# A change to a kernel

A Trainium2 kernel in raw Bass. Each change is traced through the code before it is run; then its result is given, and at the end why.

## The inputs

From the reference program:

~~~python
kernel_name = 'mk_conv_attn_hybrid_d2_conv_nchw128_6d66e5'
~~~

The reference program's inputs, by name, type and shape:

~~~text
x: float32 [8, 128, 56, 56]
L0_conv_offset_w: float32 [18, 128, 3, 3]
L0_conv_offset_b: float32 [18]
L0_conv_conv_w: float32 [128, 128, 3, 3]
L1_attn_Wq: float32 [128, 128]
L1_attn_Wk: float32 [128, 128]
L1_attn_Wv: float32 [128, 128]
L1_ffn_gate_w: float32 [64, 128]
L1_ffn_gate_b: float32 [64]
L1_ffn_weight1: float32 [64, 129, 512]
L1_ffn_weight2: float32 [64, 513, 128]
~~~

## The kernel

This version passes the check below. Parts that the changes do not touch are left out, as marked.

~~~python
from contextlib import ExitStack
import numpy as np
import concourse.bass as bass
from concourse import mybir
F32 = mybir.dt.float32
I32 = mybir.dt.int32
U32 = mybir.dt.uint32
ALU = mybir.AluOpType
ACT = mybir.ActivationFunctionType
AXX = mybir.AxisListType.X
P = 128
B, C, H, W = 8, 128, 56, 56
N = H * W
TILES = -(-N // P)
NP = TILES * P
LAST = N - (TILES - 1) * P
ALL = B * TILES
HP = H + 2
TAPS = 9
E = 64
TOP = 8
# ... lines 22 to 24 left out
CHUNK = 512
PER = CHUNK // P
# ... lines 27 to 33 left out
XW = 64
BLOCK = 2 * XW
PLANE = HP * BLOCK
RING = 5
# ... lines 38 to 42 left out
SLOTS = 32
T1_GROUPS = 4
LAG_S, LAG_V, LAG_T = 6, 7, 8
EXPERTS, WSLOTS = 4, 4
WHALF = EXPERTS * HID
NEG = -3.0e38
# ... lines 49 to 54 stand in the diff
    (1, "E", "vals", -1, 6), (1, "M", "query", -1, 6),
    (2, "L", "turn_xf", -1, 4),
    (3, "E", "logit", -1, 4), (3, "F", "gstat", 1, 0),
    (4, "L", "keys", 0, 0),
    (5, "E", "vals", 0, 0), (5, "M", "chunk", 1, 0), (5, "L", "query", 0, 0),
# ... lines 60 to 80 left out
SHARES = [(k, min(2 * CHUNK, N - k)) for k in range(0, N, 2 * CHUNK)]
# ... lines 82 to 91 left out
def misc_order():
    order = [("gstat", 0, 0)]
# ... lines 94 to 97 left out
    for step in range(END):
# ... lines 99 to 106 left out
    return sum((u[0] in MISC_BY_DVE) == mine for u in MISC_ORDER[:MISC_AT[use] + 1])
MISC_COUNT = {u: misc_count(u) for u in MISC_ORDER}
def chunks_of(i):
    total = (i + 1) * P
    return [(k, min(CHUNK, total - k)) for k in range(0, total, CHUNK)]
def chunks_in(t):
    return len(chunks_of(t % TILES)) if 0 <= t < ALL else 0
# ... lines 114 to 119 stand in the diff
    return [(b + 1, n)] if b + 1 < B and 0 <= n < ROW_GROUPS else []
def inner_rounds(step):
    return range(1, max(chunks_in(step - LAG_V), chunks_in(step - LAG_S) - 2, 2))
def ring_order():
    order = [("gstat", 0, 0)]
    for what, n in FIRST_ORDER:
# ... lines 126 to 131 stand in the diff
        order += misc_at(step, "E")
        order += [("rows", *k) for k in rows_of(step)]
# ... lines 134 to 144 stand in the diff
RING_AT = {u: k for k, u in enumerate(RING_ORDER)}
assert len(RING_AT) == len(RING_ORDER)
def slot(b, i):
    return ((GPI * b + i // PER) * PER + i % PER) % SLOTS
# ... lines 149 to 164 left out
        self.after, self.sem, self.n = after, sem, 0
# ... lines 166 to 169 left out
def hybrid_kernel(nc, x_cm, x_tok, off_w, off_b, conv_w, wq, wk, wv, gate_w, gate_b, w1, w2,
# ... lines 171 to 176 left out
    with ExitStack() as ctx:
# ... lines 178 to 182 left out
        ident = ctx.enter_context(nc.sbuf_tensor("ident", [P, P], F32))
# ... lines 184 to 193 left out
    r, at = k % WSLOTS, slice(k * EXPERTS, (k + 1) * EXPERTS)
# ... lines 195 to 200 left out
def first_part(nc, x_cm, x_tok, off_w, off_b, conv_w, wq, wk, wv, gate_w, gate_b, w1, w2, base, b1_t, b2, pooled, ident, shared, w_in,
               c_base, c_ident, c_mask, c_group, c_sel, pair_table, t2_dram, pm_dram, rz_dram):
    with ExitStack() as ctx:
        def sb(name, shape, dt=F32):
            return ctx.enter_context(nc.sbuf_tensor(name, shape, dt))
        def psum(name):
            return ctx.enter_context(nc.psum_tensor(name, [P, 512], F32))
# ... lines 208 to 213 stand in the diff
        offw_t = sb("offw_t", [P, TAPS, OFF_COLS])
        sel = sb("sel", [P, 18])
# ... lines 216 to 218 left out
        gate_t = sb("gate_t", [P, E])
        xpad = shared[:, 0:HP * XW]
# ... lines 221 to 230 stand in the diff
        g_cols = TAPS * 2 * C
        g = [shared[:, 2 * WHALF + r * g_cols:2 * WHALF + (r + 1) * g_cols].rearrange("p (n c) -> p n c", n=TAPS)
# ... lines 233 to 235 left out
        t1 = sb("t1", [P, T1_GROUPS * PER, C])
        bn_a, mv_a = sb("bn_a", [P, 6]), sb("mv_a", [P, T1_GROUPS * PER, 2])
# ... lines 238 to 259 stand in the diff
        pm_tok = middle[:, 0:TILES * E].rearrange("p (t e) -> p t e", e=E)
        qf, qi, tmp, fx1, eq, om, a = (
# ... lines 262 to 267 left out
        first_image = keys[:, 0:N]
        zero = prob[0:XW, 0:C]
# ... lines 270 to 276 stand in the diff
        x_in = sem("x_in")
# ... lines 278 to 283 left out
        stats_done, affine_done, normalised, indexed = (
            sem("stats_done"), sem("affine_done"), sem("normalised"), sem("indexed"))
        indexed_early = sem("indexed_early")
        rows_tp, rows_ev = sem("rows_tp"), sem("rows_ev")
# ... lines 288 to 293 stand in the diff
        replaced, lexp_done, rz_done, chosen = sem("replaced"), sem("lexp_done"), sem("rz_done"), sem("chosen")
        dve_link = sem("dve_link")
        def filled(after, use):
# ... lines 297 to 305 stand in the diff
            at = slot(b, k0 // P) * P
            return keys[:, at:at + w]
        block = ctx.enter_context(nc.Block())
        @block.sync
        def _(sp):
# ... lines 311 to 320 left out
            for dst, src in ((ident[:], c_ident), (raw_off, off_w.rearrange("o c a k -> o (c a k)")),
                             (group[:], c_group)):
                sp.dma_start(dst, src).then_inc(const_in, 16)
# ... lines 324 to 331 stand in the diff
            for r in range(2):
                for y, j in ((0, 0), (HP - 2, 1), (HP - 1, 0), (HP - 1, 1)):
                    sp.dma_start(cells[r][y * XW:(y + 1) * XW, j], zero).then_inc(border_in, 16)
            def load_tokens(k):
# ... lines 336 to 341 left out
                at, row = k % T1_GROUPS * PER, b * N + gr * CHUNK
# ... lines 343 to 345 left out
                else:
                    sp.dma_start(t1[0:LAST, at, :], x_tok[row:row + LAST]).then_inc(xt_in[k % T1_GROUPS], 16)
# ... lines 348 to 353 left out
            for step in range(END):
                b, s = image_of(step)
                t = step - LAG_T
                if 0 <= t < ALL:
                    tb, i = image_of(t)
# ... lines 359 to 375 left out
                if 0 <= b - 1 < B:
                    if s == LCHOSEN[-1] + 1:
# ... lines 378 to 380 left out
                        sp.dma_start(rz_dram[b - 1], rz[:]).then_inc(rz_out, 16)
# ... lines 382 to 402 left out
        def _(pool):
            after = Waits(pool)
            pool.memset(xpad[:], 0.0).then_inc(zeroed, 1)
            pool.memset(prob[:, 0:C], 0.0).then_inc(zeroed, 1)
            pool.memset(offw_t[:], 0.0).then_inc(zeroed, 1)
# ... lines 408 to 413 stand in the diff
                if t < TURN:
                    after(indexed_early, 1)
                else:
                    after(indexed, b + 1)
# ... lines 418 to 426 left out
        def _(act):
            after = Waits(act)
            def normalise(k, part):
# ... lines 430 to 432 left out
                given = first_image.rearrange("p (y x) -> p y x", x=W)[:, y0:y1, :] if k == 0 else inner
                act.activation(inner, given, ACT.Identity, bias=nb[:, 0:1], scale=rs[:, 0:1]).then_inc(normalised, 1)
            def scale_first(t, p):
# ... lines 436 to 441 left out
                for n in range(3 * p, 3 * p + 3):
                    first = g[t % RING][:, n, 0:C]
                    last = act.activation(first, first, ACT.Copy, scale=wa[:, b % 2, i * TAPS + n:i * TAPS + n + 1])
                last.then_inc(scaled, 1)
            def keep_samples(t, p):
                after(smp_tp, PIECES * t + p + 1)
                act.activation(smp_t[p][:], ring_bank(("smp", t, p))[:, 0:3 * P], ACT.Copy).then_inc(smp_ev, 1)
            def keep_rows(k, n):
# ... lines 450 to 452 left out
                act.activation(rows_out[at % 2][:], ring_bank(("rows", k, n))[:].rearrange("p (i c) -> p i c", c=C),
                               ACT.Copy).then_inc(rows_ev, 1)
            def keep_prob(t, c):
                w = chunks_of(t % TILES)[c][1]
                q = CHUNKS_BEFORE[t] + c
# ... lines 458 to 463 stand in the diff
                    return
                filled(after, use)
                if what == "chunk":
                    last = act.activation(offs[:, n % 2 * OFF_W:(n % 2 + 1) * OFF_W], ring_bank(use)[:, 0:OFF_W], ACT.Copy)
                elif what == "keys":
                    w = group_size(n) * P
                    after(scored, CHUNKS_BEFORE[max(b if n else b - 1, 0) * TILES])
# ... lines 471 to 477 stand in the diff
                    if k >= 2:
                        pb, pg = divmod(k - 2, GPI)
                        after(scored, CHUNKS_BEFORE[pb * TILES + pg * PER + group_size(pg)])
                    last = act.activation(qt[k % 2][:, 0:w], ring_bank(use)[:, 0:w], ACT.Copy)
                elif what == "turn_xf":
                    w = group_size(n) * P
                    last = act.activation(xf_t[:, 0:w], ring_bank(use)[:, 0:w], ACT.Copy)
                elif what == "logit":
                    w = min(CHUNK, N - n * CHUNK)
                    after(pm_out, 16 * b)
                    last = act.activation(logit[:, n * CHUNK:n * CHUNK + w], ring_bank(use)[0:E, 0:w], ACT.Identity,
                                          bias=gate_bias[:, 0:1])
# ... lines 490 to 500 left out
            act.activation(offw_t[:, :, 0:18], bank_r[3][:, 0:TAPS * 18].rearrange("p (t k) -> p t k", k=18),
                           ACT.Copy).then_inc(setup_ev, 1)
            for part in range(PARTS):
                normalise(0, part)
            for what, n in FIRST_ORDER:
                if what == "rows":
                    keep_rows(0, n)
                elif what == "setup":
                    after(setup_mm, 2)
                    for r in range(2):
                        act.activation(convw_t[:, 4 * r:4 * r + 4, :], ring_bank(("setup", 0, r))[:].rearrange("p (t o) -> p t o", o=P),
                                       ACT.Copy).then_inc(setup_ev, 1)
                    act.activation(convw_t[:, 8, :], ring_bank(("setup", 0, 2))[:, 0:P], ACT.Copy).then_inc(setup_ev, 1)
                    act.activation(wv_t[:], ring_bank(("setup", 0, 2))[:, P:2 * P], ACT.Copy).then_inc(setup_ev, 1)
                    act.activation(wqk[:], ring_bank(("setup", 0, 2))[:, 2 * P:3 * P], ACT.Copy, scale=SCALE).then_inc(setup_ev, 1)
                    act.activation(gate_t[:], ring_bank(("setup", 0, 2))[:, 3 * P:3 * P + E], ACT.Copy).then_inc(setup_ev, 1)
# ... lines 517 to 520 left out
            for step in range(END):
                b, s = image_of(step)
                v = step - LAG_V
                samples_first = step < ALL and chunks_in(step - LAG_S) == 1
                if samples_first:
                    for p in range(PIECES):
                        keep_samples(step, p)
# ... lines 528 to 540 stand in the diff
                    keep_rows(k, n)
                for use in misc_at(step, "F"):
                    keep_misc(use)
                if 0 <= b - 1 < B:
                    for k, (at, w) in enumerate(SHARES):
                        if s == LEXP[k]:
                            after(replaced, b)
# ... lines 548 to 565 stand in the diff
                    if early and pieces:
                        scale_first(step + 1, pieces.pop(0))
                    if c >= 2 and parts:
                        normalise(b + 1, parts.pop(0))
# ... lines 570 to 576 left out
        def _(dve):
            after = Waits(dve)
            link = Link(after, dve_link)
# ... lines 580 to 652 left out
            def index_rows(k, tiles):
# ... lines 654 to 657 left out
                dve.scalar_tensor_tensor(table_of(idx, k, tiles), qy, float(BLOCK), d, ALU.mult, ALU.add)\
                   .then_inc(indexed_early if tiles == EARLY_TILES else indexed, 1)
# ... lines 660 to 665 left out
            def add_second(t, p):
# ... lines 667 to 670 left out
                for n in range(3 * p, 3 * p + 3):
                    first = g[t % RING][:, n, 0:C]
                    last = dve.scalar_tensor_tensor(first, g[t % RING][:, n, C:],
                                                    wb[:, b % 2, i * TAPS + n:i * TAPS + n + 1], first,
                                                    ALU.mult, ALU.add)
                last.then_inc(sampled, 1)
            def keep_scores(t, c):
# ... lines 678 to 686 stand in the diff
                    return
                filled(after, use)
                if what == "gstat":
                    last = dve.tensor_copy(gstat[:, 0:2], ring_bank(use)[:, 0:2])
                elif what == "turn":
# ... lines 692 to 711 left out
            for p in range(PIECES):
                add_second(0, p)
# ... lines 714 to 725 stand in the diff
                    after(t2_done, t + 1)
                    link(dve.bn_stats(bn_b[:], t2[k % 2][:, j, :]))
                    dve.bn_aggr(mv_b[:, k % 2 * PER + j, :], bn_b[:]).then_inc(stats_b, 1)
                for c in range(min(chunks_in(ts), 3)):
                    keep_scores(ts, c)
                n = step - 1
                if 0 <= n < ALL and (n % TILES % PER == PER - 1 or n % TILES == TILES - 1):
                    nb_, i = image_of(n)
# ... lines 734 to 743 stand in the diff
                    m, k = i % PER + 1, GPI * tb + i // PER
                    at, first = k % 2 * PER, slot(tb, i - m + 1)
                    after(stats_b, t + 1)
                    if tb >= 1 and i >= PER:
                        filled(after, ("pooled", tb - 1, 0))
                    elif tb >= 2:
                        filled(after, ("pooled", tb - 2, 0))
                    y = rsqrt(mv_b[:, at:at + m, 1], m)
                    for j in range(m):
                        dve.tensor_scalar(xf[:, first + j, :], t2[k % 2][:, j, :], mv_b[:, at + j, 0:1], y[:, j:j + 1],
# ... lines 754 to 759 stand in the diff
                    after(xt_in[k % T1_GROUPS], 16 * (k // T1_GROUPS + 1))
                    dve.tensor_tensor(row, ring_bank(("conv", step, 0))[:, 0:P], row, ALU.add).then_inc(t1_done, 1)
# ... lines 762 to 780 stand in the diff
                    if s == STATS_A:
# ... lines 782 to 800 left out
                if 0 <= b - 1 < B:
                    if s == LREPLACE:
                        link(dve.max(top[:], best[:].rearrange("e n k -> e (n k)")))
                        dve.tensor_scalar(lmax[:], top[:, 0:1], -1.0, None, ALU.mult)
                        dve.match_replace(rest, top[:], logit[:, 0:N], NEG).then_inc(replaced, 1)
# ... lines 806 to 810 left out
                    if s == LCHOSEN[-1]:
                        after(rz_out, 16 * (b - 1))
                        link(dve.tensor_reduce(rz[:], zsum[:], AXX, ALU.add))
                        dve.reciprocal(rz[:], rz[:]).then_inc(rz_done, 1)
        @block.tensor
        def _(pe):
            after = Waits(pe)
            def free_ring(use):
                k = RING_AT[use]
                if k >= BANKS:
                    what, t, n = RING_ORDER[k - BANKS]
                    if what == "smp":
                        after(smp_ev, PIECES * t + n + 1)
                    elif what == "rows":
# ... lines 825 to 830 stand in the diff
                        after(setup_ev, (2, 3, 7)[n])
                    elif what != "prob":
                        emptied(after, (what, t, n))
                    else:
                        after(prob_ev, CHUNKS_BEFORE[t] + n + 1)
# ... lines 836 to 842 left out
            def fill_misc(use):
                what, b, n = use
                free_ring(use)
                bank = ring_bank(use)
# ... lines 847 to 849 left out
                elif what == "chunk":
                    after(normalised, PARTS * b + min(8 * n + 8, H - 1) * PARTS // H + 1)
                    rows = xpad[:].rearrange("p (y x) -> p y x", x=XW)
# ... lines 853 to 857 left out
                elif what == "turn":
                    emptied(after, ("chunk", b, min(2 * n + 1, OFF_CHUNKS - 1)))
                    for k in range(min(TURN, TILES - TURN * n)):
                        last = pe.matmul(bank[:, k * 18:(k + 1) * 18], offs[:, k * P:(k + 1) * P], sel[:],
                                         start=True, stop=True)
                elif what == "keys":
# ... lines 864 to 870 stand in the diff
                        last = pe.matmul(bank[:, k * P:(k + 1) * P], key_chunk(b, n * CHUNK + k * P, P), wv_t[:],
                                         start=True, stop=True)
                elif what == "query":
                    w = group_size(n) * P
                    last = pe.matmul(bank[:, 0:w], wqk[:], key_chunk(b, n * CHUNK, w), start=True, stop=True)
# ... lines 876 to 894 left out
                elif what == "turn_pooled":
                    emptied(after, ("pooled", b, 0))
                    last = pe.transpose(bank[:, 0:E], pooled_rows, ident[0:E, 0:E])
                last.then_inc(misc_mm, 1)
            after(const_in, 16 * 3)
            for n in range(TAPS):
                last = pe.transpose(bank_r[3][:, n * 18:(n + 1) * 18],
# ... lines 902 to 908 stand in the diff
                    turn_rows(0, k)
                elif what == "setup":
                    after(weights_in, 16 * 10)
                    first = [ring_bank(("setup", 0, r)) for r in range(3)]
                    for r in range(3):
                        free_ring(("setup", 0, r))
# ... lines 915 to 923 stand in the diff
                    fill_misc((what, 0, k))
            after(setup_ev, 7)
            for step in range(END):
                ts, v = step - LAG_S, step - LAG_V
                b, i = image_of(step)
                def turn_samples(p):
                    use = ("smp", step, p)
                    bank = ring_bank(use)
# ... lines 932 to 945 left out
                def scores(c):
                    tb, ti = image_of(ts)
                    k0, w = chunks_of(ti)[c]
# ... lines 949 to 954 stand in the diff
                    use = ("prob", v, c)
                    k0, w = chunks_of(v % TILES)[c]
                    after(exp_done, v + 1)
                    free_ring(use)
# ... lines 959 to 964 stand in the diff
                    q = CHUNKS_BEFORE[v] + c
                    after(prob_ev, q + 1)
                    if c == 0:
                        emptied(after, ("vals", tb, ti // PER))
# ... lines 969 to 978 stand in the diff
                for c in range(min(chunks_in(ts), 3)):
# ... lines 980 to 984 left out
                if step < ALL:
                    products(0)
# ... lines 987 to 1001 stand in the diff
                    if c - 1 < chunks_in(v):
                        attend(c - 1)
                    if c == 1:
                        for use in misc_at(step, "M"):
# ... lines 1006 to 1011 stand in the diff
    G = EXPERTS
# ... lines 1013 to 1016 left out
    PAIRS = B // 2
    CH = [(k, min(CHUNK, N - k)) for k in range(0, N, CHUNK)]
# ... lines 1019 to 1025 left out
    with ExitStack() as ctx:
        def sb(name, shape):
            return ctx.enter_context(nc.sbuf_tensor(name, shape, F32))
        def psum(name):
            return ctx.enter_context(nc.psum_tensor(name, [P, 512], F32))
        def sem(name):
            return ctx.enter_context(nc.semaphore(name))
# ... lines 1033 to 1036 left out
        rz = sb("rz_all", [P, PAIRS])
# ... lines 1038 to 1052 left out
        turned, biased = sem("turned"), sem("biased")
# ... lines 1054 to 1101 left out
        def _(act):
            act.wait_ge(padded, 1)
            act.wait_ge(padded_d, 1)
            act.activation(pooled_t[:, :, 0:B].rearrange("p e b -> p b e"), pooled[:], ACT.Copy).then_inc(pooled_ev, 1)
# ... lines 1106 to 1116 left out
            def keep_turned(units):
                for n in units:
                    if n % 2:
                        b, j = divmod(n, UNITS)
                        k0, w = CH[j]
                        act.wait_ge(res_tp, n + 1)
                        act.activation(res[:, b, k0:k0 + w], bank_q[1][:, 0:w], ACT.Copy).then_inc(res_a, 1)
            for k in range(ROUNDS + 3):
                if k < ROUNDS:
                    act.wait_ge(first_mm, k + 1)
                    if k >= 2:
                        act.wait_ge(turned, k - 1)
                    act.activation(hsb[k % 2][:], bank_h[k % 2][:], ACT.Copy).then_inc(first_ev, 1)
# ... lines 1130 to 1147 left out
        def _(dve):
            dve.memset(pooled_t[:, E // 2:, :], 0.0).then_inc(padded_d, 1)
            def keep_turned(units):
                for n in units:
                    if n % 2 == 0:
                        b, j = divmod(n, UNITS)
                        k0, w = CH[j]
                        dve.wait_ge(res_tp, n + 1)
                        dve.tensor_copy(res[:, b, k0:k0 + w], bank_q[0][:, 0:w]).then_inc(res_d, 1)
            for k in range(ROUNDS + 2):
                keep_turned(part_of_round(k, 0))
                t, y = k - 1, k - 2
                if 0 <= t < ROUNDS:
                    dve.wait_ge(turned, t + 1)
                    if t >= 2:
                        dve.wait_ge(gelued, t - 1)
                    bias = b1_t[:, t * G:(t + 1) * G, :].rearrange("p e j -> p j e")
# ... lines 1165 to 1185 left out
            for n in range(B * UNITS):
                q, h = divmod(n, 2)
                p, j = divmod(q, UNITS)
                k0, w = CH[j]
                piece = res[:, 2 * p + h, k0:k0 + w]
                dve.wait_ge(spreaded, n + 1)
                dve.tensor_tensor(piece, bank_r[n % 8][:, 0:w], piece, ALU.add).then_inc(added, 1)
        @block.tensor
        def _(pe):
            pe.wait_ge(pooled_ev, 1)
            def first(k):
# ... lines 1197 to 1203 left out
            def turn(k):
# ... lines 1205 to 1210 left out
                last.then_inc(turned, 1)
# ... lines 1212 to 1221 left out
            def turn_tokens(units):
                for n in units:
                    b, j = divmod(n, UNITS)
                    piece = 2 * b + (j >= HALF)
                    k0, w = CH[j]
# ... lines 1227 to 1247 left out
            for n in range(B * UNITS):
                q, h = divmod(n, 2)
                p, j = divmod(q, UNITS)
                k0, w = CH[j]
# ... lines 1252 to 1261 left out
def shape_constants():
    pixel = np.arange(TILES * P).reshape(TILES, P).T
    inside = pixel < N
    y = np.where(inside, pixel // W + 1, 1)
    x = np.where(inside, pixel % W + 1, 1)
# ... lines 1267 to 1273 stand in the diff
            ((of[:, None] == of[None, :]) * (GROUPS / C * XW / W)).astype(np.float32), sel]
def kernel(**inputs):
# ... lines 1276 to 1279 left out
    given = [x.reshape(B, C, N), np.ascontiguousarray(x.transpose(0, 2, 3, 1)).reshape(B * N, C)]
    given += [np.ascontiguousarray(inputs[n]) for n in _WEIGHTS] + shape_constants()
    arrays, args = {}, []
    for i, a in enumerate(given):
        arrays[f"in_{i}_dram"] = a
        args.append(nc.dram_tensor(f"in_{i}_dram", a.shape, mybir.dt.from_np(a.dtype), kind="ExternalInput").ap())
    args.append(nc.dram_tensor("out_dram", (B, C, N), F32, kind="ExternalOutput").ap())
# ... lines 1287 to 1289 left out
~~~

## The check

Each version is built for the chip and then run in the instruction-level simulator with its race detector on. The run must end, and the outputs must be finite and agree with the reference within bounds. A version can fail by a data race, a semaphore race, a deadlock, NaN or inf, wrong values, a read of memory that it has not written, or a refusal by the build. The simulator fills memory that was never written with NaN and refuses most reads of bytes that still belong to an earlier tile.

## Change 1, to the kernel above

~~~diff
--- before.py
+++ after.py
@@ -49,6 +49,9 @@
 EPS = 1e-5
 RSQRT_GUESS = float(0x5f3759df)
 MIDDLE = 12 * P
+BLK = 32
+BLKS = P // BLK
+WIDE = frozenset(range(4, TILES))
 END = ALL + 16
 MISC = (
     (0, "E", "vals", -1, 5), (0, "M", "query", -1, 5), (0, "L", "keys", -1, 6),
@@ -114,6 +117,10 @@
 CHUNKS_BEFORE = [0]
 for _t in range(ALL):
     CHUNKS_BEFORE.append(CHUNKS_BEFORE[-1] + chunks_in(_t))
+def is_wide(t):
+    return 0 <= t < ALL and t % TILES in WIDE
+def wide_before(t):
+    return sum(is_wide(u) for u in range(t))
 def rows_of(step):
     b, s = divmod(step, TILES)
     n = s - ROWS_STEP
@@ -126,6 +133,8 @@
         order += [("setup", 0, r) for r in range(3)] if what == "setup" else [(what, 0, n)]
     for step in range(END):
         ts, v = step - LAG_S, step - LAG_V
+        if is_wide(v):
+            order.append(("back", v, 0))
         if step < ALL:
             order += [("smp", step, p) for p in range(PIECES)]
         order += [("score", ts, c) for c in range(min(chunks_in(ts), 3))]
@@ -134,11 +143,14 @@
         if step < ALL:
             order.append(("conv", step, 0))
         order += misc_at(step, "F")
-        order += [("prob", v, c) for c in range(min(chunks_in(v), 2))]
+        turned = 0 if is_wide(v) else chunks_in(v)
+        order += [("prob", v, c) for c in range(min(turned, 2))]
         for c in inner_rounds(step):
-            order += [("prob", v, c + 1)] if c + 1 < chunks_in(v) else []
+            order += [("prob", v, c + 1)] if c + 1 < turned else []
             order += [("score", ts, c + 2)] if c + 2 < chunks_in(ts) else []
             order += misc_at(step, "M") if c == 1 else []
+        if is_wide(ts):
+            order.append(("cross", ts, 0))
         order += misc_at(step, "L")
     return order
 RING_ORDER = ring_order()
@@ -208,6 +220,7 @@
         def sem(name):
             return ctx.enter_context(nc.semaphore(name))
         mask = sb("mask", [P, CHUNK + P])
+        mask_wide = mask[:, CHUNK:].rearrange("p (b k) -> p b k", b=BLKS)
         group = sb("group", [P, P])
         off_bias = sb("off_bias", [P, 18])
         gate_bias = sb("gate_bias", [E, 1])
@@ -221,10 +234,8 @@
         offs = sb("offs", [P, 2 * OFF_W])
         pos_all = sb("pos", [P, TILES, 18])
         bn_x = offs[:, 0:OFF_CHUNKS * 6].rearrange("p (a k) -> p a k", k=6)
-        mv_x = sb("mv_x", [P, 2])
-        gstat = sb("gstat", [P, 4])
-        nb = sb("nb", [P, 1])
-        rs = sb("rs", [P, 1])
+        norm = sb("norm", [P, 8])
+        mv_x, gstat, nb, rs = norm[:, 0:2], norm[:, 2:6], norm[:, 6:7], norm[:, 7:8]
         wa = sb("wa", [P, 2, TILES * TAPS])
         wb = sb("wb", [P, 2, TILES * TAPS])
         idx = sb("idx", [P, 2, TILES * TAPS], U32)
@@ -238,22 +249,21 @@
         bn_b, mv_b = sb("bn_b", [P, 6]), sb("mv_b", [P, 2 * PER, 2])
         ln = sb("ln", [P, 5, PER])
         keys = sb("keys", [P, SLOTS * P])
-        vals = sb("vals", [P, SLOTS, P])
+        vals = sb("vals", [P, SLOTS, P + 1])
         qt = [sb(f"qt{r}", [P, CHUNK]) for r in range(2)]
         prob = sb("prob", [P, 2 * NP - P])
-        cmax = [sb(f"cmax{r}", [P, 8]) for r in range(2)]
-        nmax = [sb(f"nmax{r}", [P, 1]) for r in range(2)]
-        total = [sb(f"total{r}", [P, 1]) for r in range(2)]
+        cmax = [sb(f"cmax{r}", [P, 7, BLKS]) for r in range(2)]
+        nmax = [sb(f"nmax{r}", [P, BLKS]) for r in range(2)]
+        wmax, neg = sb("wmax", [P, BLKS]), sb("neg", [BLKS, BLK])
         inv_total = sb("inv_total", [P, 1])
         prob_t = [sb(f"prob_t{r}", [P, CHUNK]) for r in range(3)]
         t2 = [sb(f"t2_{r}", [P, PER, C]) for r in range(2)]
         xf = sb("xf", [P, SLOTS, C])
         xf_t = sb("xf_t", [P, CHUNK])
         logit = sb("logit", [E, NP])
-        lmax = sb("lmax", [E, 1])
-        zsum = sb("zsum", [E, len(SHARES)])
-        rz = sb("rz", [E, 1])
-        top = sb("top", [E, TOP])
+        route = sb("route", [E, 2 + len(SHARES) + TOP])
+        lmax, rz = route[:, 0:1], route[:, 1:2]
+        zsum, top = route[:, 2:2 + len(SHARES)], route[:, 2 + len(SHARES):]
         best = sb("best", [E, GPI, TOP])
         middle = prob[:, MIDDLE:MIDDLE + N]
         rest = middle[0:E, :]
@@ -270,7 +280,7 @@
         cells = [t.rearrange("(q j) c -> q j c", j=2) for t in pair_table]
         bank_r = [psum(f"bank_r{r}") for r in range(BANKS)]
         bank_o = psum("bank_o")
-        attn_ps = bank_o[:, 0:P]
+        attn_ps, total = bank_o[:, 0:P], bank_o[:, P:P + 1]
         const_in, weights_in, late_in = sem("const_in"), sem("weights_in"), sem("late_in")
         zeroed, border_in = sem("zeroed"), sem("border_in")
         setup_mm, setup_ev = sem("setup_mm"), sem("setup_ev")
@@ -288,6 +298,8 @@
         scaled, sampled, smp_tp, smp_ev = sem("scaled"), sem("sampled"), sem("smp_tp"), sem("smp_ev")
         conv_done, t1_done, stats_a, xn_done = sem("conv_done"), sem("t1_done"), sem("stats_a"), sem("xn_done")
         scored, score_ev, max_done, exp_done = sem("scored"), sem("score_ev"), sem("max_done"), sem("exp_done")
+        score_copied, wide_max, cross_mm, crossed, back_mm = (
+            sem("score_copied"), sem("wide_max"), sem("cross_mm"), sem("crossed"), sem("back_mm"))
         prob_tp, prob_ev = sem("prob_tp"), sem("prob_ev")
         attended, t2_done, stats_b, xf_done = sem("attended"), sem("t2_done"), sem("stats_b"), sem("xf_done")
         misc_mm, misc_ev_a, misc_ev_d = sem("misc_mm"), sem("misc_ev_a"), sem("misc_ev_d")
@@ -297,9 +309,15 @@
             after(misc_mm, MISC_AT[use] + 1)
         def emptied(after, use):
             after(misc_ev_d if use[0] in MISC_BY_DVE else misc_ev_a, MISC_COUNT[use])
+        def prob_start(t):
+            return 0 if t % 2 == 0 else 2 * NP - P - (t % TILES + 1) * P
         def prob_at(t, k0, w):
-            start = 0 if t % 2 == 0 else 2 * NP - P - (t % TILES + 1) * P
-            return prob[:, start + k0:start + k0 + w]
+            return prob[:, prob_start(t) + k0:prob_start(t) + k0 + w]
+        def prob_blocks(t, k0, w):
+            start, n = prob_start(t), t % TILES + 1
+            return prob[:, start:start + n * P].rearrange("p (b k) -> p b k", b=BLKS)[:, :, k0 // BLKS:(k0 + w) // BLKS]
+        def wide_scores_before(t):
+            return sum(chunks_in(u) for u in range(t) if is_wide(u))
         def ring_bank(use):
             return bank_r[RING_AT[use] % BANKS]
         def key_chunk(b, k0, w):
@@ -324,8 +342,8 @@
             for dst, src in ((sel[:], c_sel), (off_bias[:], off_b.unsqueeze(0).broadcast_to([P, 18])),
                              (base, c_base.rearrange("p (t k) -> p t k", k=18)),
                              (raw_conv, conv_w.rearrange("o c a k -> o (c a k)")),
-                             (vals[:, 0, :], wq), (vals[:, 1, :], wk), (vals[:, 2, :], wv),
-                             (vals[0:E, 3, :], gate_w), (mask[:], c_mask),
+                             (vals[:, 0, 0:P], wq), (vals[:, 1, 0:P], wk), (vals[:, 2, 0:P], wv),
+                             (vals[0:E, 3, 0:P], gate_w), (mask[:], c_mask),
                              (gate_bias[:], gate_b.rearrange("(e a) -> e a", a=1))):
                 sp.dma_start(dst, src).then_inc(weights_in, 16)
             after(zeroed, 6)
@@ -408,6 +426,7 @@
             pool.memset(offs[:], 0.0).then_inc(zeroed, 1)
             pool.memset(t1[:], 0.0).then_inc(zeroed, 1)
             pool.memset(logit[:], 0.0).then_inc(zeroed, 1)
+            pool.memset(vals[:, :, P:], 1.0).then_inc(zeroed, 1)
             after(border_in, 16 * 8)
             for t in range(ALL):
                 b, i = image_of(t)
@@ -458,6 +477,21 @@
                 after(prob_tp, q + 1)
                 act.activation(prob_t[q % 3][:, 0:w], ring_bank(("prob", t, c))[:, 0:w], ACT.Copy)\
                    .then_inc(prob_ev, 1)
+            def copy_scores(t, c):
+                if not is_wide(t):
+                    return
+                k0, w = chunks_of(t % TILES)[c]
+                q = CHUNKS_BEFORE[t] + c
+                after(scored, q + 1)
+                if c == chunks_in(t) - 1:
+                    after(score_ev, q + 1)
+                if c == 0:
+                    after(prob_ev, CHUNKS_BEFORE[max(t - 1, 0)])
+                if t % TILES >= MIDDLE // P:
+                    after(indexed, min(t // TILES + 2, B))
+                act.activation(prob_blocks(t, k0, w),
+                               ring_bank(("score", t, c))[:, 0:w].rearrange("p (b k) -> p b k", b=BLKS), ACT.Copy)\
+                   .then_inc(score_copied, 1)
             def keep_misc(use):
                 what, b, n = use
                 if what in MISC_BY_DVE:
@@ -471,7 +505,7 @@
                     last = act.activation(key_chunk(b, n * CHUNK, w), ring_bank(use)[:, 0:w], ACT.Copy)
                 elif what == "vals":
                     at, m = slot(b, n * PER), group_size(n)
-                    last = act.activation(vals[:, at:at + m, :],
+                    last = act.activation(vals[:, at:at + m, 0:P],
                                           ring_bank(use)[:, 0:m * P].rearrange("p (t c) -> p t c", c=P), ACT.Copy)
                 elif what == "query":
                     w, k = group_size(n) * P, GPI * b + n
@@ -528,13 +562,19 @@
                 if 0 <= v < ALL:
                     r = v % 2
                     after(max_done, v + 1)
-                    after(t2_done, v - 1)
-                    row = prob_at(v, 0, (v % TILES + 1) * P)
-                    act.activation(row, row, ACT.Exp, bias=nmax[r][:, 0:1], accum_out=total[r][:, 0:1])\
-                       .then_inc(exp_done, 1)
+                    if is_wide(v):
+                        rows = prob_blocks(v, 0, (v % TILES + 1) * P)
+                        for k in range(BLKS):
+                            last = act.activation(rows[:, k, :], rows[:, k, :], ACT.Exp, bias=nmax[r][:, k:k + 1])
+                    else:
+                        row = prob_at(v, 0, (v % TILES + 1) * P)
+                        last = act.activation(row, row, ACT.Exp, bias=nmax[r][:, 0:1])
+                    last.then_inc(exp_done, 1)
                 if step < ALL and not samples_first:
                     for p in range(PIECES):
                         keep_samples(step, p)
+                for c in range(min(chunks_in(step - LAG_S), 3)):
+                    copy_scores(step - LAG_S, c)
                 for use in misc_at(step, "E"):
                     keep_misc(use)
                 for k, n in rows_of(step):
@@ -548,18 +588,21 @@
                             after(rz_done, b - 1)
                             act.activation(logit[:, at:at + w], logit[:, at:at + w], ACT.Exp, bias=lmax[:, 0:1],
                                            accum_out=zsum[:, k:k + 1]).then_inc(lexp_done, 1)
-                if chunks_in(v):
+                turned = 0 if is_wide(v) else chunks_in(v)
+                if turned:
                     keep_prob(v, 0)
                 parts = list(range(PARTS)) if s == NORMALISE and b + 1 < B else []
                 early = chunks_in(v) >= 3
                 pieces = list(range(PIECES)) if step + 1 < ALL else []
                 while pieces and not early:
                     scale_first(step + 1, pieces.pop(0))
-                if chunks_in(v) >= 2:
+                if turned >= 2:
                     keep_prob(v, 1)
                 for c in inner_rounds(step):
-                    if c + 1 < chunks_in(v):
+                    if c + 1 < turned:
                         keep_prob(v, c + 1)
+                    if c + 2 < chunks_in(step - LAG_S):
+                        copy_scores(step - LAG_S, c + 2)
                     if c == 1:
                         for use in misc_at(step, "M"):
                             keep_misc(use)
@@ -678,9 +721,24 @@
                 k0, w = chunks_of(t % TILES)[c]
                 q = CHUNKS_BEFORE[t] + c
                 after(scored, q + 1)
-                m = mask[:, CHUNK + P - w:] if c == chunks_in(t) - 1 else mask[:, 0:w]
+                if is_wide(t):
+                    bank = ring_bank(("score", t, c))[:, 0:w].rearrange("p (b k) -> p b k", b=BLKS)
+                    if c == chunks_in(t) - 1:
+                        link(dve.tensor_tensor(bank[:, :, w // BLKS - BLK:], bank[:, :, w // BLKS - BLK:], mask_wide, ALU.add))
+                    dve.tensor_reduce(cmax[t % 2][:, c, :], bank, AXX, ALU.max).then_inc(score_ev, 1)
+                    return
+                m = mask[:, CHUNK - w:CHUNK] if c == chunks_in(t) - 1 else mask[:, 0:1].broadcast_to([P, w])
                 dve.tensor_tensor_reduce(prob_at(t, k0, w), ring_bank(("score", t, c))[:, 0:w], m, 1.0, NEG, ALU.add, ALU.max,
-                                         cmax[t % 2][:, c:c + 1]).then_inc(score_ev, 1)
+                                         cmax[t % 2][:, c, 0:1]).then_inc(score_ev, 1)
+            def turn_blocks(t, c):
+                k0, w = chunks_of(t % TILES)[c]
+                q = CHUNKS_BEFORE[t] + c
+                after(exp_done, t + 1)
+                after(attended, q - 2)
+                if c == 0 and not is_wide(t - 1):
+                    after(prob_ev, q)
+                dve.transpose(prob_t[q % 3][:, 0:w].rearrange("p (j b q) -> p b j q", b=BLKS, q=BLK),
+                              prob_blocks(t, k0, w).rearrange("p b (j k) -> p b j k", k=BLK)).then_inc(prob_ev, 1)
             def keep_misc(use):
                 what, b, n = use
                 if what not in MISC_BY_DVE:
@@ -714,12 +772,15 @@
             for step in range(END):
                 b, s = image_of(step)
                 ts, v, t = step - LAG_S, step - LAG_V, step - LAG_T
+                if is_wide(v):
+                    after(back_mm, wide_before(v + 1))
+                    after(exp_done, v - 1)
+                    dve.tensor_copy(nmax[v % 2][:], ring_bank(("back", v, 0))[:, 0:BLKS]).then_inc(max_done, 1)
                 if 0 <= t < ALL:
                     tb, i = image_of(t)
                     k, j = GPI * tb + i // PER, i % PER
-                    after(exp_done, t + 1)
-                    link(dve.reciprocal(inv_total[:], total[t % 2][:]))
-                    after(attended, t + 1)
+                    after(attended, CHUNKS_BEFORE[t + 1])
+                    link(dve.reciprocal(inv_total[:], total))
                     after(t2_out[k % 2], 16 * (k // 2))
                     dve.scalar_tensor_tensor(t2[k % 2][:, j, :], attn_ps, inv_total[:, 0:1], t1[:, t1_slot(t), :],
                                              ALU.mult, ALU.add).then_inc(t2_done, 1)
@@ -734,10 +795,10 @@
                     m = i % PER + 1
                     at, first = t1_slot(n - m + 1), slot(nb_, i - m + 1)
                     after(stats_a, n + 1)
-                    after(attended, (nb_ if i >= PER else nb_ - 1) * TILES)
+                    after(attended, CHUNKS_BEFORE[max(nb_ if i >= PER else nb_ - 1, 0) * TILES])
                     y = rsqrt(mv_a[:, at:at + m, 1], m)
                     for j in range(m):
-                        dve.tensor_scalar(vals[:, first + j, :], t1[:, at + j, :], mv_a[:, at + j, 0:1], y[:, j:j + 1],
+                        dve.tensor_scalar(vals[:, first + j, 0:P], t1[:, at + j, :], mv_a[:, at + j, 0:1], y[:, j:j + 1],
                                           ALU.subtract, ALU.mult).then_inc(xn_done, 1)
                 if 0 <= t < ALL and (t % TILES % PER == PER - 1 or t % TILES == TILES - 1):
                     tb, i = image_of(t)
@@ -754,6 +815,9 @@
                                           ALU.subtract, ALU.mult).then_inc(xf_done, 1)
                 for use in misc_at(step, "E") + misc_at(step, "F"):
                     keep_misc(use)
+                blocks = list(range(chunks_in(v))) if is_wide(v) else []
+                if blocks:
+                    turn_blocks(v, blocks.pop(0))
                 if step < ALL:
                     k, row = GPI * b + s // PER, t1[:, t1_slot(step), :]
                     after(conv_done, step + 1)
@@ -762,19 +826,33 @@
                     after(t1_done, step + 1)
                     link(dve.bn_stats(bn_a[:], row))
                     dve.bn_aggr(mv_a[:, t1_slot(step), :], bn_a[:]).then_inc(stats_a, 1)
+                if blocks:
+                    turn_blocks(v, blocks.pop(0))
                 pieces = list(range(PIECES)) if step + 1 < ALL else []
                 for c in inner_rounds(step):
+                    if blocks:
+                        turn_blocks(v, blocks.pop(0))
                     if c + 2 < chunks_in(ts):
                         keep_scores(ts, c + 2)
                     if chunks_in(v) >= 4 and c >= 2 and pieces:
                         add_second(step + 1, pieces.pop(0))
                 if 0 <= ts < ALL:
                     after(score_ev, CHUNKS_BEFORE[ts + 1])
-                    after(exp_done, ts - 1)
-                    dve.tensor_reduce(nmax[ts % 2][:, 0:1], cmax[ts % 2][:, 0:chunks_in(ts)], AXX, ALU.max,
-                                      negate=True).then_inc(max_done, 1)
+                    given = cmax[ts % 2][:, 0:chunks_in(ts), :].rearrange("p c b -> p b c")
+                    if is_wide(ts):
+                        after(cross_mm, wide_before(ts))
+                        dve.tensor_reduce(wmax[:], given, AXX, ALU.max).then_inc(wide_max, 1)
+                    else:
+                        after(exp_done, ts - 1)
+                        dve.tensor_reduce(nmax[ts % 2][:, 0:1], given[:, 0, :], AXX, ALU.max, negate=True)\
+                           .then_inc(max_done, 1)
                 for p in pieces:
                     add_second(step + 1, p)
+                if is_wide(ts):
+                    after(cross_mm, wide_before(ts + 1))
+                    after(back_mm, wide_before(ts))
+                    dve.tensor_reduce(neg[:], ring_bank(("cross", ts, 0))[0:BLKS, 0:P].rearrange("b (i q) -> b q i", i=BLKS),
+                                      AXX, ALU.max, negate=True).then_inc(crossed, 1)
                 for use in misc_at(step, "M") + misc_at(step, "L"):
                     keep_misc(use)
                 if b + 1 < B:
@@ -825,6 +903,12 @@
                         after(rows_ev, ROW_GROUPS * t + n + 1)
                     elif what == "score":
                         after(score_ev, CHUNKS_BEFORE[t] + n + 1)
+                        if is_wide(t):
+                            after(score_copied, wide_scores_before(t) + n + 1)
+                    elif what == "cross":
+                        after(crossed, wide_before(t + 1))
+                    elif what == "back":
+                        after(max_done, t + 1)
                     elif what == "conv":
                         after(t1_done, t + 1)
                     elif what == "setup":
@@ -864,7 +948,7 @@
                     at, m = slot(b, n * PER), group_size(n)
                     after(xn_done, b * TILES + n * PER + m)
                     for k in range(m):
-                        last = pe.transpose(bank[:, k * P:(k + 1) * P], vals[:, at + k, :], ident[:])
+                        last = pe.transpose(bank[:, k * P:(k + 1) * P], vals[:, at + k, 0:P], ident[:])
                 elif what == "vals":
                     emptied(after, ("keys", b, n))
                     for k in range(group_size(n)):
@@ -902,7 +986,7 @@
                                     raw_off.rearrange("o (c t) -> o c t", t=TAPS)[:, :, n], ident[0:18, 0:18])
             last.then_inc(setup_mm, 1)
             fill_misc(("gstat", 0, 0))
-            after(zeroed, 6)
+            after(zeroed, 7)
             after(setup_ev, 1)
             for what, k in FIRST_ORDER:
                 if what == "rows":
@@ -915,9 +999,9 @@
                     for n in range(TAPS):
                         pe.transpose(first[n // 4][:, n % 4 * P:(n % 4 + 1) * P],
                                      raw_conv.rearrange("o (c t) -> o c t", t=TAPS)[:, :, n], ident[:])
-                    pe.transpose(first[2][:, P:2 * P], vals[:, 2, :], ident[:])
-                    pe.matmul(first[2][:, 2 * P:3 * P], vals[:, 0, :], vals[:, 1, :], start=True, stop=True)
-                    pe.transpose(first[2][:, 3 * P:3 * P + E], vals[0:E, 3, :], ident[0:E, 0:E]).then_inc(setup_mm, 1)
+                    pe.transpose(first[2][:, P:2 * P], vals[:, 2, 0:P], ident[:])
+                    pe.matmul(first[2][:, 2 * P:3 * P], vals[:, 0, 0:P], vals[:, 1, 0:P], start=True, stop=True)
+                    pe.transpose(first[2][:, 3 * P:3 * P + E], vals[0:E, 3, 0:P], ident[0:E, 0:E]).then_inc(setup_mm, 1)
                 else:
                     if what == "turn":
                         after(weights_in, 16 * 10)
@@ -949,6 +1033,15 @@
                     emptied(after, ("query", tb, ti // PER))
                     free_ring(("score", ts, c))
                     k, at = GPI * tb + ti // PER, ti % PER * P
+                    if is_wide(ts):
+                        bank, cols = ring_bank(("score", ts, c)), w // BLKS
+                        sets = key_chunk(tb, k0, w).rearrange("p (j i k) -> p i j k", i=BLKS, k=BLK)
+                        for n in range(BLKS):
+                            for m in range(BLKS):
+                                last = pe.matmul(bank[m * BLK:(m + 1) * BLK, n * cols:(n + 1) * cols].rearrange("q (j k) -> q j k", k=BLK),
+                                                 qt[k % 2][:, at + n * BLK:at + (n + 1) * BLK], sets[:, m], start=True, stop=True)
+                        last.then_inc(scored, 1)
+                        return
                     pe.matmul(ring_bank(("score", ts, c))[:, 0:w], qt[k % 2][:, at:at + P], key_chunk(tb, k0, w),
                               start=True, stop=True).then_inc(scored, 1)
                 def turn_prob(c):
@@ -959,6 +1052,18 @@
                     for n in range(w // P):
                         last = pe.transpose(ring_bank(use)[:, n * P:(n + 1) * P], prob_at(v, k0 + n * P, P), ident[:])
                     last.then_inc(prob_tp, 1)
+                def cross():
+                    free_ring(("cross", ts, 0))
+                    after(wide_max, wide_before(ts + 1))
+                    pe.transpose(ring_bank(("cross", ts, 0))[0:BLKS, 0:P], wmax[:], ident[:]).then_inc(cross_mm, 1)
+                def back():
+                    use = ("back", v, 0)
+                    free_ring(use)
+                    after(crossed, wide_before(v + 1))
+                    for m in range(BLKS):
+                        last = pe.matmul(ring_bank(use)[m * BLK:(m + 1) * BLK, 0:BLKS], neg[:], ident[0:BLKS, 0:BLKS],
+                                         start=True, stop=True)
+                    last.then_inc(back_mm, 1)
                 def attend(c):
                     tb, ti = image_of(v)
                     k0, w = chunks_of(ti)[c]
@@ -969,10 +1074,11 @@
                         after(t2_done, v)
                     for n in range(w // P):
                         at = k0 // P + n
-                        last = pe.matmul(attn_ps, prob_t[q % 3][:, n * P:(n + 1) * P], vals[:, slot(tb, at), :],
+                        last = pe.matmul(bank_o[:, 0:P + 1], prob_t[q % 3][:, n * P:(n + 1) * P], vals[:, slot(tb, at), :],
                                          start=(at == 0), stop=(at == ti))
-                    if c == chunks_in(v) - 1:
-                        last.then_inc(attended, 1)
+                    last.then_inc(attended, 1)
+                if is_wide(v):
+                    back()
                 if step < ALL:
                     for p in range(PIECES):
                         turn_samples(p)
@@ -987,15 +1093,16 @@
                     products(1)
                 for use in misc_at(step, "F"):
                     fill_misc(use)
-                if chunks_in(v):
+                turned = 0 if is_wide(v) else chunks_in(v)
+                if turned:
                     turn_prob(0)
                 if step < ALL:
                     products(2)
-                if chunks_in(v) >= 2:
+                if turned >= 2:
                     turn_prob(1)
                 rounds = inner_rounds(step)
                 for c in rounds:
-                    if c + 1 < chunks_in(v):
+                    if c + 1 < turned:
                         turn_prob(c + 1)
                     if c + 2 < chunks_in(ts):
                         scores(c + 2)
@@ -1006,6 +1113,8 @@
                             fill_misc(use)
                 if rounds.stop - 1 < chunks_in(v):
                     attend(rounds.stop - 1)
+                if is_wide(ts):
+                    cross()
                 for use in misc_at(step, "L"):
                     fill_misc(use)
 def second_part(nc, w1, w2, b1_t, b2, pooled, ident, shared, w_in, t2_dram, pm_dram, rz_dram, o_dram, out):
@@ -1267,7 +1376,10 @@
     tap = np.arange(TAPS)
     base = np.concatenate([y[:, :, None] + (tap // 3 - 1), x[:, :, None] + (tap % 3 - 1)], axis=2)
     mask = np.zeros((P, CHUNK + P), np.float32)
-    mask[:, CHUNK:] = np.where(np.arange(P)[None, :] > np.arange(P)[:, None], NEG, 0.0)
+    row, col = np.arange(P)[:, None], np.arange(P)[None, :]
+    mask[:, CHUNK - P:CHUNK] = np.where(col > row, NEG, 0.0)
+    key, query = row // BLK * BLK + col % BLK, col // BLK * BLK + row % BLK
+    mask[:, CHUNK:] = np.where(key > query, NEG, 0.0)
     of = np.arange(P) // (C // GROUPS)
     sel = (np.arange(P)[:, None] % OFF_COLS == np.arange(18)[None, :]).astype(np.float32)
     return [base.reshape(P, TILES * 18).astype(np.float32), np.eye(P, dtype=np.float32), mask,
~~~

### Trace

1. The hunks in order.
- Constants: `BLK=32`, `BLKS=4`, `WIDE` = tiles 4..24 of each image.
- `is_wide`, `wide_before`, and ring order: uses `back` and `cross` are added, and `prob` uses are dropped for wide tiles.
- Buffers: `mask_wide` aliases the tail of `mask`; `norm` and `route` pack small tensors; `vals` rows grow to 129; `cmax`, `nmax` are per block; `wmax`, `neg` are new; `total` moves to `bank_o[:, 128]`.
- Semaphores: `score_copied`, `wide_max`, `cross_mm`, `crossed`, `back_mm`. `attended` now counts chunks, and `zeroed` reaches 7.
- Act: `copy_scores`, four-block Exp, no `keep_prob` for wide tiles.
- DVE: a reduce without an SBUF copy, `turn_blocks`, the `nmax` copy, `wmax`, `neg`.
- PE: 16 blocked matmuls per wide score chunk, `cross`, `back`, and a 129-column attend.
- Host: a new mask layout.

2. Is the blocked score layout right? Matmul (n, m) writes `bank[m*32:(m+1)*32, n*cols:(n+1)*cols]` from query block n and key blocks m. Partition is (m, q) and the free index is (n, j, k). For w=512, cols=128 and j has 4 values. The mask has key = row//32*32 + col%32 and query = col//32*32 + row%32, the same layout, added at `w // BLKS - BLK:`, the last j. The 16 outputs are disjoint and nothing accumulates across them, so clearing bits with `start=True` does no harm.

3. Is the maximum per query right? `cmax[:, c, :]` is per (m, q, n). `wmax` reduces over c, `cross` transposes it to [4, 128], and the reduce over `"b (i q) -> b q i"` takes the maximum over m and negates. `back` multiplies `neg` [4, 32] by the 4×4 identity into each quadrant, giving [q, n] on partitions (m, q). The Exp bias `nmax[r][:, k:k+1]` matches block k. Values hold.

4. Does the transpose restore order? Input p=(m,q), free (b, j, k); 32×32 blocks give p=(m,k), free (j, b, q): key m*32+k of key tile j, query b*32+q. That is the lhsT `attend` reads. The shapes are [128, 4, j, 32] on both sides. DVE transposes 32×32 blocks SBUF to SBUF, so this is legal in kind.

5. Who writes the ones column? `pool.memset(vals[:, :, P:], 1.0)` makes `zeroed` 7, and PE waits `after(zeroed, 7)`. Weight DMAs and later writers are limited to `0:P`. The sum lands in `bank_o[:, 128]`, DVE waits `after(attended, CHUNKS_BEFORE[t + 1])`, and PE's next group waits `after(t2_done, v)`.

6. Can `prob_ev` be met by the wrong engine, now that Act and DVE both increment it? Entering t=4, DVE waits `after(prob_ev, q)` because tile 3 is not wide. Entering t=25, Act needs `prob_tp`, which PE raises after attending tile 24, which itself waited on `prob_ev`. Ordered. For `prob_t`, slot q%3 was last read by chunk q-3, and `after(attended, q - 2)` covers that.

7. `max_done` order: tile 3 at step 9, tile 4 at step 11; tile 24 at the start of step 31, tile 25 late in step 31. Monotonic, all from DVE. `nmax` reuse waits `exp_done` v-1, which covers tile v-2.

8. Does Act's writing of `prob` overtake older readers? The same half was used by t-2; `after(prob_ev, CHUNKS_BEFORE[max(t - 1, 0)])` covers its turning. The `middle` region starts at column 12P, and tiles with i≥12 wait `indexed`. Further users of `middle` lie partly in lines left out. No conflict is visible in print.

9. Deadlock? Step 31, v=24: `back` needs `crossed` from step 30, where PE's `cross` follows `attend`, which needs `turn_blocks`; DVE issues those before `wmax` and `neg`. Act's last-chunk copy needs `score_ev`, issued by DVE without waiting for that copy. No cycle shows.

10. Now the PSUM score bank of a wide tile. DVE: `after(scored, q + 1)`, then `tensor_reduce(cmax..., bank)`. Act: `after(scored, q + 1)`, then a Copy from the same `ring_bank(("score", t, c))`. Only `if c == chunks_in(t) - 1: after(score_ev, q + 1)` orders them. Tile 4 has 640 keys, chunks 512 and 128, so chunk 0 is not last. Both engines are released by one increment and read all 128 partitions of one bank. The Trainium skill's PSUM page says ScalarE against VectorE on the same bank and quadrant raises a collision, reads against reads included. Nothing orders these two; tile 24 has six such chunks.

11. Same-engine dependence on Act: the Exp at step v+7 reads `prob_blocks(v, ...)`, which Act's own copies wrote at step v+6. The Exp waits only `max_done`. That chain runs back_mm, crossed, cross_mm, wide_max, score_ev; none follows `score_copied`. Could PE's bank recycling carry it? For tile 24, `score(24, 6)` is followed in the ring by `cross`, any L misc use and `back`, so reuse of its bank is not shown to precede `back`; at least for small misc counts the last copy reaches the Exp through no semaphore. The VectorE page reports that program order alone does not make such a same-engine read safe, with a ScalarE instance too. The kernel's own DVE code waits on its own `stats_a` a step later. On Act no such wait is printed. The Exp also rewrites the bytes in place.

12. Remaining places: bank release for wide scores waits both `score_ev` and `score_copied`, with counts from `wide_scores_before(t) + n + 1`, which match Act's increments in c order. The masked in-place add has one PSUM operand, a mask in SBUF and a `link` before the reduce. GpSimd touches no PSUM. Space changes are small.

13. Weighing: arithmetic, masks, counts and liveness hold. Two ordering gaps remain. First met, at tile 4 chunk 0, is the unordered Act and DVE access to one PSUM bank; second is the Act copy feeding the Act Exp without a completion wait. Both belong to the data-race class. The doubt is whether the detector counts read against read, or trusts Act's own queue order. The forecast is a data race.

Verdict before the run: it fails with a data race (chance of passing: 40 in 100).

### Result

The version failed with a data race.

~~~text
PsumBankConflict: PSUM bank conflict (core 0): Activation READ(bank_r6) and the earlier DVE READ(bank_r6) both use PSUM bank 6, partitions 0-31, and nothing orders them: the earlier instruction is DVE instruction #283 and engine Activation is only synchronized with DVE instructions through #278.
Prior Instruction I-13526 : DVE TensorReduce wait:S[scored]>=5 out=[dt.float32@cmax0_set:[[28, 128], [1, 4]]] in=[dt.float32@bank_r6_set:[[512, 128], [128, 4], [1, 128]]] op=AluOpType.max axis=AxisListType.X  update:S[score_ev]++1
Current Instruction I-6420 : ACT Activation wait:S[prob_ev]>=3 out=[dt.float32@prob_set:[[6272, 128], [160, 4], [1, 128]]] in=[dt.float32@bank_r6_set:[[512, 128], [1, 512]], 0, 1, 0] func=ActivationFunctionType.Copy  update:S[score_copied]++1
~~~

## Trying a fix

Step 10 found it: DVE #283's `cmax0` reduction and Activation's copy into `prob` both read `bank_r6`; Activation knows DVE only through #278. `after(score_ev, q + 1)` must cover every chunk. Step 11's copy-to-Exp gap needs its own wait on `score_copied`.

~~~diff
--- before.py
+++ after.py
@@ -484,6 +484,5 @@
                 q = CHUNKS_BEFORE[t] + c
                 after(scored, q + 1)
-                if c == chunks_in(t) - 1:
-                    after(score_ev, q + 1)
+                after(score_ev, q + 1)
                 if c == 0:
                     after(prob_ev, CHUNKS_BEFORE[max(t - 1, 0)])
@@ -564,4 +563,5 @@
                     after(max_done, v + 1)
                     if is_wide(v):
+                        after(score_copied, wide_scores_before(v + 1))
                         rows = prob_blocks(v, 0, (v % TILES + 1) * P)
                         for k in range(BLKS):
~~~

Each copy now follows the reduction that raises `score_ev` to q + 1, and the Exp follows all copies of its tile, issued one step earlier. DVE reaches a chunk's reduction without needing that chunk's copy, so no new cycle shows in the printed order. Counts match the copies. The main remaining risk is a hidden fault in left-out users of `middle` or `attended`, whose meaning changed; a pass is still likelier. Chance of passing: 75 in 100.

The patched version deadlocked.

~~~text
DeadlockException: Deadlock detected!
simulate(): machine quiescent with 27 timeline(s) still parked — deadlock:
  core 0 I-15736: parked on SemWait { wait: SyncWait { sync_type: semaphore, id: 140, ant_name: Some("scaled"), wait_mode: sem_ge_imm, wait_value: Some(100), wait_reg: None }, receive_overhead_ns: 7 }
  core 0 I-15737: parked on DeviceAcquire { device: Engine { engine: DVE, component: WAIT_STAGE }, role: OTHER, parts: DeviceParts { mask: 65535, mode: 0 } }
  core 0 I-15738: parked on DeviceAcquire { device: Engine { engine: DVE, component: WAIT_STAGE }, role: OTHER, parts: DeviceParts { mask: 65535, mode: 0 } }
  core 0 I-15740: parked on DeviceAcquire { device: Engine { engine: DVE, component: WAIT_STAGE }, role: OTHER, parts: DeviceParts { mask: 65535, mode: 0 } }
[cut]
~~~

### A second try, on top of the first

The run shows the first fault gone and another, which it hid, in its place. The printed DVE wait `scaled` >= 100 is 3 * 33 + 1: three taps per piece suggest three pieces per tile, so it is likely `add_second(33, 0)` in step 32, though the message is cut before any Activation wait. There Activation reaches `keep_prob(25, 0)` before `scale_first(33, 0)`. One image has 4 + 87 = 91 chunks, so q is 91 and `after(prob_tp, q + 1)` asks for 92. Change 1 stops `turn_prob` for wide tiles, so `prob_tp` has four increments from tiles 0 to 3 and a fifth from tile 25. The stale line needs the narrow chunks only: 92 less the 87 wide ones is 5. `prob_ev` still counts every chunk.

~~~diff
--- before.py
+++ after.py
@@ -475,5 +475,5 @@
                 w = chunks_of(t % TILES)[c][1]
                 q = CHUNKS_BEFORE[t] + c
-                after(prob_tp, q + 1)
+                after(prob_tp, q + 1 - wide_scores_before(t))
                 act.activation(prob_t[q % 3][:, 0:w], ring_bank(("prob", t, c))[:, 0:w], ACT.Copy)\
                    .then_inc(prob_ev, 1)
~~~

`wide_scores_before(t)` is zero through tile 3 and 87 at tile 25, so each `keep_prob` now waits for exactly its own `turn_prob`; later images add 87 each. `prob_t` slots stay guarded, because that transpose follows tile 24's attends on PE. From image 1 on the run enters ground no run has covered, so a further fault may show; the printed counts otherwise agree. Chance of passing: 77 in 100.

The patched version passed the check.

The pass confirms the `prob_tp` count: tile 25 now waits for 5. With every copy behind its reduction, the patch cures both faults the runs met; on a chip the patched version was not run. It gives up the overlap of a copy with the reduction of its own bank, which is forbidden. The `score_copied` wait was never tested alone, so step 11's need for it stays unproven by the runs. Three pieces per tile was inferred from the printed loops over three taps, since the line that sets `PIECES` is left out. The cut message does not show Activation's wait; the pass after that one count was changed bears the reading out.

## Why change 1 failed

The Trainium skill's PSUM page decides the first fault: two engines may not use one bank and quadrant unordered, read against read included. It measured this pairing as raising `PSUM_COLLISION` and returning mostly wrong data. Before the change only DVE read the score banks, and Act's Exp came after `max_done`. The second fault's rule: a wait's count must be reachable from the increments still issued; every tile raised `prob_tp` before.

The trace in hindsight. The forecast of a data race was right, and step 10 decided it; its 640 keys and six non-last chunks of tile 24 recount correctly. The result settles that read against read counts.

Step 9's "No cycle shows" missed the hang that the first try's run then met: its search did not recount `prob_tp`. Step 6's "which PE raises" is false for the count that Act asks at tile 25, although the order it describes holds. Step 13's "counts and liveness hold" is false too.

Step 11's missing completion wait is supplied in the patched version by `after(score_copied, wide_scores_before(v + 1))`; no message tests it. Step 11 rested partly on unprinted ring entries, step 8 on left-out users of `middle`.

To carry over. When a change lets a second engine read or write a PSUM bank in a quadrant that another engine uses, order the two accesses every time, here for every chunk and not only the masked one. When some tiles stop raising a semaphore, recount every remaining wait on it, here `prob_tp`.
